# A change to a kernel

A Trainium2 kernel in Tile for eight cores. Each change is traced through the code before it is run; then its result is given, and at the end why.

## The inputs

From the reference program:

~~~python
kernel_name = 'mk_xattn_ffn_d1_seqx_r8_e41e6f'
~~~

The reference program's inputs, by name, type and shape, before any split over the cores:

~~~text
x: bfloat16 [32, 64, 256]
ctx_2048: bfloat16 [32, 64, 256]
L0_ffn_gate_kernel: bfloat16 [256, 8]
L0_ffn_w0_kernel: bfloat16 [8, 256, 512]
L0_ffn_w1_kernel: bfloat16 [8, 256, 512]
L0_ffn_wo_kernel: bfloat16 [8, 512, 256]
~~~

## The kernel

This version passes the check below.

~~~python
import numpy as np
from concourse import mybir, bass
ACT = mybir.ActivationFunctionType
ALU = mybir.AluOpType
BF = mybir.dt.bfloat16
F32 = mybir.dt.float32
I32 = mybir.dt.int32
NE, D, M = 8, 256, 512
NT, NH, C = 2, 16, 64
NWARM = 8
def input_shard_spec():
    m = ("core_a", "core_b", "hbm")
    return {"x": (m, None, None), "ctx_2048": (m, None, None)}
def _consts():
    p = np.arange(128)
    ident = np.eye(128)
    tri = (p[:, None] < p[None, :]).astype(np.float32) - 256.0 * np.eye(128)
    hm = (p[:, None] // 8 == np.arange(NH)[None, :]).astype(np.float32)
    iota = np.broadcast_to(np.arange(C) - 256.0, (128, C))
    ones = np.full((128, 128), 1.0 / D)
    return hm, np.concatenate([ident, tri, iota, ones], axis=1)
def kernel(tc, ins, outs):
    nc = tc.nc
    x, ctx = ins["x"], ins["ctx_2048"]
    gate, w0, w1, wo = (ins["L0_ffn_" + n + "_kernel"] for n in ("gate", "w0", "w1", "wo"))
    out = outs[0]
    import ml_dtypes
    hm_np, k_np = _consts()
    kd = nc.inline_tensor(k_np.astype(ml_dtypes.bfloat16), name="kconst")
    hd = nc.inline_tensor(hm_np.astype(np.float32), name="kheads")
    KW = k_np.shape[1]
    ENG = mybir.EngineType
    with tc.tile_pool(name="cst", bufs=1) as cst, tc.tile_pool(name="wts", bufs=1) as wts, \
            tc.tile_pool(name="act", bufs=1) as act, tc.tile_pool(name="pt", bufs=4) as ptp, \
            tc.tile_pool(name="ps", bufs=3, space=bass.MemoryType.PSUM) as ps, \
            tc.tile_pool(name="po", bufs=1, space=bass.MemoryType.PSUM) as po, \
            tc.tile_pool(name="pm", bufs=1, space=bass.MemoryType.PSUM) as pm:
        xs = act.tile([128, NT, 256], BF, name="xs")
        cs = act.tile([128, NT, 256], BF, name="cs")
        kc = cst.tile([128, KW], BF, name="kc")
        hm = cst.tile([128, NH], F32, name="hm")
        gb = wts.tile([128, 2, NE], BF, name="gb")
        xv = x[:, :, :].flatten_outer_dims().rearrange("(t p) d -> p t d", t=NT)
        cv = ctx[:, :, :].flatten_outer_dims().rearrange("(t p) d -> p t d", t=NT)
        nc.sync.dma_start(out=xs[:, 0], in_=xv[:, 0])
        nc.scalar.dma_start(out=cs[:], in_=cv)
        nc.sync.dma_start(out=hm[:], in_=hd[:, :])
        nc.sync.dma_start(out=xs[:, 1], in_=xv[:, 1])
        nc.sync.dma_start(out=kc[:], in_=kd[:, :])
        nc.sync.dma_start(out=gb[:], in_=gate[:, :].rearrange("(k p) e -> p k e", p=128))
        ident, tri = kc[:, 0:128], kc[:, 128:256]
        iota, ones = kc[:, 256:256 + C], kc[:, 256 + C:384 + C]
        w0s, w1s, wos = [], [], []
        for e in range(NE):
            a = wts.tile([128, 2, M], BF, name=f"w0_{e}")
            b = wts.tile([128, 2, M], BF, name=f"w1_{e}")
            c = wts.tile([128, 4, D], BF, name=f"wo_{e}")
            nc.sync.dma_start(out=a[:], in_=w0[e].rearrange("(k p) m -> p k m", p=128))
            nc.sync.dma_start(out=b[:], in_=w1[e].rearrange("(k p) m -> p k m", p=128))
            nc.sync.dma_start(out=c[:], in_=wo[e].rearrange("(k p) d -> p k d", p=128))
            w0s.append(a), w1s.append(b), wos.append(c)
        warm = cst.tile([128, 512], BF, name="warm")
        e0 = cst.tile([128, 2], F32, name="e0")
        eps = cst.tile([128, 1], F32, name="eps")
        q = act.tile([128, NT, 256], BF, name="q")
        kms = [[act.tile([128, 256], BF, name=f"km{t}_{h}") for h in range(NH)] for t in range(NT)]
        vT = [act.tile([128, 2, NH, 9], BF, name=f"vT{t}") for t in range(NT)]
        xT = [act.tile([128, 2, 128], BF, name=f"xT{t}") for t in range(NT)]
        gh = wts.tile([128, 2, NE], BF, name="gh")
        gl = wts.tile([128, 2, NE], BF, name="gl")
        mv = [act.tile([128, 2], F32, name=f"mv{t}") for t in range(NT)]
        rs = [act.tile([128, 1], F32, name=f"rs{t}") for t in range(NT)]
        x1 = [act.tile([128, 256], F32, name=f"x1_{t}") for t in range(NT)]
        xg = [[act.tile([128, NE, C], BF, name=f"xg{t}{c}") for c in range(2)] for t in range(NT)]
        DT = [act.tile([128, 4, 128], BF, name=f"DT{t}") for t in range(NT)]
        mine = [act.tile([128, 256], BF, name=f"mine{t}") for t in range(NT)]
        every = [act.tile([128, 8, 256], BF, name=f"every{t}") for t in range(NT)]
        V, A, G, PE = nc.vector, nc.scalar, nc.gpsimd, nc.tensor
        def stats(src, dst, tag):
            st = act.tile([128, 6], F32, name="st" + tag)
            V.bn_stats(st[:], src)
            yield
            V.bn_aggr(dst, st[:])
        def rsqrt_steps(dst, var, tag):
            v = act.tile([128, 1], F32, name="v" + tag)
            y = act.tile([128, 1], F32, name="y" + tag)
            z = act.tile([128, 1], F32, name="z" + tag)
            a = act.tile([128, 1], F32, name="a" + tag)
            b = act.tile([128, 1], F32, name="b" + tag)
            V.tensor_scalar(v[:], var, 1e-5, 256.0, ALU.add, ALU.mult)
            yield
            V.tensor_scalar(y[:].bitcast(I32), v[:].bitcast(I32), -0.5, float(0x5F3759DF), ALU.mult, ALU.add)
            yield
            V.scalar_tensor_tensor(a[:], y[:], v[:], y[:], ALU.mult, ALU.mult)
            yield
            V.scalar_tensor_tensor(z[:], a[:], -3.0, y[:], ALU.add, ALU.mult)
            yield
            V.scalar_tensor_tensor(b[:], z[:], v[:], z[:], ALU.mult, ALU.mult)
            yield
            V.scalar_tensor_tensor(dst, b[:], -12.0, z[:], ALU.add, ALU.mult)
        def mkq(t):
            V.tensor_scalar(q[:, t], xs[:, t], mv[t][:, 0:1], rs[t][:], ALU.subtract, ALU.mult)
        def mkkm(t, h, eng=V):
            eng.tensor_scalar_mul(kms[t][h][:], cs[:, t, :], hm[:, h:h + 1])
        def mkT(src, tag):
            tp = (pm if tag == "m" else po).tile([128, NT, 2, 128], BF, name="tp", tag=tag)
            for t in range(NT):
                for c in range(2):
                    PE.transpose(tp[:, t, c, :], src[:, t, c * 128:(c + 1) * 128], ident)
            return tp
        def cpv(tp, t):
            V.tensor_copy(vT[t][:, :, :, 0:8], tp[:, t].rearrange("p c (h e) -> p c h e", e=8))
        def mkgate():
            gm = pm.tile([128, NE], F32, name="gm", tag="m")
            gf = wts.tile([128, 2, NE], F32, name="gf")
            for c in range(2):
                PE.matmul(gm[:], ones, gb[:, c, :], start=c == 0, stop=c == 1)
            V.tensor_tensor(gf[:], gb[:], gm[:].unsqueeze(1).broadcast_to([128, 2, NE]), ALU.subtract)
            V.tensor_copy(gh[:], gf[:])
            V.tensor_tensor(gl[:], gf[:], gh[:], ALU.subtract)
        class Chain:
            def __init__(self, t, ops):
                self.t, self.ops = t, ops
                self.it = self.run()
            def step(self, n=1):
                for _ in range(n):
                    next(self.it, None)
            def run(self):
                t, ops = self.t, self.ops
                rc = act.tile([128, 2, NH], F32, name=f"rc{t}")
                on = act.tile([128, 2, NH, 8], BF, name=f"on{t}")
                V.reciprocal(rc[:], ops[:, :, :, 8])
                V.tensor_tensor(on[:], ops[:, :, :, 0:8],
                                rc[:].unsqueeze(3).broadcast_to([128, 2, NH, 8]), ALU.mult)
                onf = on[:].rearrange("p c h e -> p c (h e)")
                yield "on"
                tpo = pm.tile([128, 256], BF, name="tpo", tag="m")
                for mc in range(2):
                    PE.transpose(tpo[:, mc * 128:(mc + 1) * 128], onf[:, mc], ident)
                V.tensor_tensor(x1[t][:], tpo[:], xs[:, t], ALU.add)
                lg = pm.tile([128, NE], F32, name="lg", tag="m")
                k = 0
                for src in (xT[t][:], onf):
                    for c in range(2):
                        for g in (gh, gl):
                            PE.matmul(lg[:], src[:, c, :], g[:, c, :], start=k == 0, stop=k == 7)
                            k += 1
                L = act.tile([128, NE], F32, name=f"L{t}")
                mx = act.tile([128, 8], F32, name=f"mx{t}")
                mask = act.tile([128, NE], BF, name=f"mask{t}")
                mv2 = act.tile([128, 2], F32, name=f"mv2{t}")
                rs2 = act.tile([128, 1], F32, name=f"rs2{t}")
                xh = act.tile([128, 256], BF, name=f"xh{t}")
                sg = stats(x1[t][:], mv2[:], f"h{t}")
                next(sg)
                V.tensor_copy(L[:], lg[:])
                next(sg, None)
                V.max(mx[:], L[:])
                rq = rsqrt_steps(rs2[:], mv2[:, 1:2], f"h{t}")
                next(rq)
                V.tensor_scalar(mask[:], L[:], mx[:, 1:2], None, ALU.is_ge)
                next(rq)
                yield "mask"
                pp = pm.tile([128, NE], F32, name="pp", tag="m")
                PE.matmul(pp[:], tri, mask[:], start=True, stop=True)
                next(rq)
                next(rq)
                Dm = act.tile([128, NE, C], BF, name=f"D{t}")
                V.tensor_tensor(Dm[:], iota.unsqueeze(1).broadcast_to([128, NE, C]),
                                pp[:].unsqueeze(2).broadcast_to([128, NE, C]), ALU.is_equal)
                next(rq)
                next(rq, None)
                V.tensor_scalar(xh[:], x1[t][:], mv2[:, 0:1], rs2[:], ALU.subtract, ALU.mult)
                dd = act.tile([128, 1], F32, name=f"dd{t}")
                V.scalar_tensor_tensor(dd[:], mx[:, 0:1], mx[:, 1:2], rs2[:], ALU.subtract, ALU.mult)
                yield "xh"
                xp = ps.tile([128, 2, NE, C], F32, name="xp", tag="s")
                for c in range(2):
                    PE.matmul(xp[:, c].rearrange("p e s -> p (e s)"), xh[:, c * 128:(c + 1) * 128],
                              Dm[:].rearrange("p e s -> p (e s)"), start=True, stop=True)
                if t == 0:
                    V.tensor_copy(xg[t][0][:], xp[:, 0])
                else:
                    A.copy(xg[t][0][:], xp[:, 0])
                V.tensor_copy(xg[t][1][:], xp[:, 1])
                yield "xg"
                th = act.tile([128, 1], F32, name=f"th{t}")
                A.activation(th[:], dd[:], ACT.Tanh, scale=0.5)
                c2 = act.tile([128, 1], F32, name=f"c2{t}")
                cw = act.tile([128, NE], F32, name=f"cw{t}")
                V.tensor_scalar(c2[:], th[:], -0.5, 0.5, ALU.mult, ALU.add)
                V.tensor_scalar(cw[:], L[:], mx[:, 0:1], th[:], ALU.is_ge, ALU.mult)
                cwb = act.tile([128, NE], BF, name=f"cwb{t}")
                V.tensor_scalar(cwb[:], cw[:], c2[:], None, ALU.add)
                Dw = act.tile([128, NE, C], BF, name=f"Dw{t}")
                V.tensor_tensor(Dw[:], Dm[:], cwb[:].unsqueeze(2).broadcast_to([128, NE, C]), ALU.mult)
                yield "dw"
                dt_ = pm.tile([128, 4, 128], BF, name="dt_", tag="m")
                for k in range(4):
                    PE.transpose(dt_[:, k], Dw[:, 2 * k:2 * k + 2, :].rearrange("p e s -> p (e s)"), ident)
                A.copy(DT[t][:], dt_[:])
                yield "dt"
        class Moe:
            def __init__(self, t):
                self.t = t
                self.hp, self.its = {}, {}
                self.ysb = [act.tile([128, 256], BF, name=f"ysb{t}{k}") for k in range(4)]
                self.acc = None
            def h(self, k, mcs=range(4)):
                t = self.t
                if k not in self.hp:
                    self.hp[k] = ps.tile([128, 2, 4, 2, C], F32, name="hp", tag="s")
                for wi, ws in ((0, w0s), (1, w1s)):
                    for j in range(2):
                        e = 2 * k + j
                        for mc in mcs:
                            for c in range(2):
                                PE.matmul(self.hp[k][:, wi, mc, j, :], ws[e][:, c, mc * 128:(mc + 1) * 128],
                                          xg[t][c][:, e, :], start=c == 0, stop=c == 1)
            def g(self, k, mcs=range(4)):
                lo, hi = mcs[0], mcs[-1] + 1
                if k not in self.its:
                    self.its[k] = [None] * 4
                si = ptp.tile([128, 4, 2, C], BF, name="si")
                it = ptp.tile([128, 4, 2, C], BF, name="it")
                A.activation(si[:, lo:hi], self.hp[k][:, 0, lo:hi], ACT.Silu)
                V.tensor_tensor(it[:, lo:hi], si[:, lo:hi], self.hp[k][:, 1, lo:hi], ALU.mult)
                for mc in mcs:
                    self.its[k][mc] = it
            def y(self, k, mcs=range(4)):
                if mcs[0] == 0:
                    self.yp = ps.tile([128, 256], F32, name="yp", tag="s")
                for mc in mcs:
                    for j in range(2):
                        PE.matmul(self.yp[j * 64:(j + 1) * 64, :], self.its[k][mc][:, mc, j, :],
                                  wos[2 * k + j][:, mc, :], start=mc == 0, stop=mc == 3)
                if mcs[-1] == 3:
                    A.copy(self.ysb[k][:], self.yp[:])
            def s(self, k):
                if self.acc is None:
                    self.acc = po.tile([128, 256], F32, name="acc", tag="o")
                PE.matmul(self.acc[:], DT[self.t][:, k, :], self.ysb[k][:], start=k == 0, stop=k == 3)
            def fin(self):
                V.tensor_tensor(mine[self.t][:], x1[self.t][:], self.acc[:], ALU.add)
        ops_t, pts = {}, {}
        def S(i):
            t, g = divmod(i, 8)
            sp = ps.tile([128, 2, 2, 256], F32, name="sp", tag="s")
            for j in range(2):
                h = 2 * g + j
                for c in range(2):
                    PE.matmul(sp[:, j, c, :], kms[t][h][:, c * 128:(c + 1) * 128], q[:, t, :],
                              start=True, stop=True)
            pt = ptp.tile([128, 2, 2, 256], BF, name="pt")
            A.activation(pt[:], sp[:], ACT.Exp, scale=8.0 ** -0.5)
            pts[i] = pt
        def AV(i):
            t, g = divmod(i, 8)
            if g == 0:
                ops_t[t] = po.tile([128, 2, NH, 9], F32, name="ops", tag="o")
            for j in range(2):
                h = 2 * g + j
                for mc in range(2):
                    for c in range(2):
                        PE.matmul(ops_t[t][:, mc, h, :], pts[i][:, j, c, mc * 128:(mc + 1) * 128],
                                  vT[t][:, c, h, :], start=c == 0, stop=c == 1)
        with tc.collective(replica_groups=[list(range(8))], shared_outs=[e[:] for e in every], sems=2) as cc:
            with tc.manual_schedule(engines={ENG.PE, ENG.Activation, ENG.DVE}):
                V.memset(warm[:], 0.0)
                V.memset(e0[:], 1.0)
                V.memset(eps[:], 1e-5)
                G.memset(vT[0][:], 1.0)
                G.memset(vT[1][:], 1.0)
                A.activation(e0[:, 0:1], e0[:, 1:2], ACT.Sqrt)
                wp = pm.tile([128, 512], F32, name="wp", tag="m")
                for i in range(NWARM):
                    PE.matmul(wp[:], warm[:, 0:128], warm[:], start=True, stop=True)
                s0 = stats(xs[:, 0], mv[0][:], "q0")
                next(s0), next(s0, None)
                A.activation(rs[0][:], mv[0][:, 1:2], ACT.Sqrt, bias=eps[:])
                A.activation(e0[:, 0:1], e0[:, 1:2], ACT.Exp)
                tv = mkT(cs, "m")
                tx = mkT(xs, "o")
                mkkm(0, 0)
                V.reciprocal(rs[0][:], rs[0][:])
                mkkm(0, 1)
                mkq(0)
                s1 = stats(xs[:, 1], mv[1][:], "q1")
                mkkm(0, 2), mkkm(0, 3)
                cpv(tv, 0)
                for h in range(8, 16):
                    mkkm(1, h, G)
                S(0)
                S(1)
                V.tensor_copy(xT[0][:], tx[:, 0])
                V.tensor_copy(xT[1][:], tx[:, 1])
                next(s1)
                mkkm(0, 4)
                next(s1, None)
                mkkm(0, 5)
                cpv(tv, 1)
                r1 = rsqrt_steps(rs[1][:], mv[1][:, 1:2], "q1")
                for h in range(6, 16):
                    mkkm(0, h)
                    next(r1, None)
                mkq(1)
                for i in range(2, 5):
                    S(i)
                    AV(i - 2)
                mkgate()
                for h in range(8):
                    mkkm(1, h)
                for i in range(5, 10):
                    S(i)
                    AV(i - 2)
                c0 = Chain(0, ops_t[0])
                m0, m1 = Moe(0), Moe(1)
                c0.step()
                S(10)
                AV(8)
                S(11)
                c0.step()
                AV(9)
                S(12)
                AV(10)
                c0.step()
                S(13)
                AV(11)
                S(14)
                AV(12)
                c0.step()
                S(15)
                AV(13)
                A.activation(e0[:, 0:1], e0[:, 1:2], ACT.Silu)
                c0.step()
                m0.h(0)
                AV(14)
                AV(15)
                c1 = Chain(1, ops_t[1])
                c1.step()
                m0.h(1)
                m0.g(0)
                c1.step()
                c0.step()
                m0.h(2)
                m0.y(0)
                m0.g(1)
                c1.step()
                m0.h(3)
                m0.y(1)
                m0.s(0)
                c1.step()
                m0.g(2)
                m0.y(2)
                m0.s(1)
                m0.g(3)
                c1.step()
                m1.h(0)
                m0.y(3)
                m0.s(2)
                c1.step()
                m1.g(0)
                m1.h(1)
                m0.s(3)
                m0.fin()
                m1.g(1)
                m1.y(0)
                m1.h(2)
                m1.g(2)
                m1.y(1)
                m1.s(0)
                m1.h(3, [0, 1])
                m1.g(3, [0, 1])
                m1.h(3, [2, 3])
                m1.g(3, [2, 3])
                m1.y(2)
                m1.s(1)
                m1.y(3, [0, 1])
                m1.s(2)
                m1.y(3, [2, 3])
                m1.s(3)
                m1.fin()
            ov = out[:, :, :].flatten_outer_dims().rearrange("(r t p) d -> p t r d", t=NT, p=128)
            for t in range(NT):
                cc.remote_dma_broadcast_einops(every[t][:], mine[t][:], remote_sem=cc.sems[t],
                                               repeat="R P F -> S P R F")
            for t in range(NT):
                cc.wait_inc(cc.sems[t], 16, acquire=[every[t][:]])
                nc.sync.dma_start(out=ov[:, t], in_=every[t][:])
~~~

## The check

Each version is built for the chip and then run in the instruction-level simulator with its race detector on. The run must end, and the outputs must be finite and agree with the reference within bounds. A version can fail by a data race, a semaphore race, a deadlock, NaN or inf, wrong values, a read of memory that it has not written, or a refusal by the build. The simulator fills memory that was never written with NaN and refuses most reads of bytes that still belong to an earlier tile. Tile gives a tile its slot at its first write; tiles of one tag take their slots in the order in which the code first writes them, while other ready work may be reordered; a deadlock over slots is found when the kernel is built.

## Change 1, to the kernel above

~~~diff
--- before.py
+++ after.py
@@ -70,7 +70,7 @@
         gl = wts.tile([128, 2, NE], BF, name="gl")
         mv = [act.tile([128, 2], F32, name=f"mv{t}") for t in range(NT)]
         rs = [act.tile([128, 1], F32, name=f"rs{t}") for t in range(NT)]
-        x1 = [act.tile([128, 256], F32, name=f"x1_{t}") for t in range(NT)]
+        x1 = act.tile([128, 256], F32, name="x1_0")
         xg = [[act.tile([128, NE, C], BF, name=f"xg{t}{c}") for c in range(2)] for t in range(NT)]
         DT = [act.tile([128, 4, 128], BF, name=f"DT{t}") for t in range(NT)]
         mine = [act.tile([128, 256], BF, name=f"mine{t}") for t in range(NT)]
@@ -121,127 +121,166 @@
         class Chain:
             def __init__(self, t, ops):
                 self.t, self.ops = t, ops
-                self.it = self.run()
-            def step(self, n=1):
-                for _ in range(n):
-                    next(self.it, None)
-            def run(self):
+            def norm(self):
                 t, ops = self.t, self.ops
                 rc = act.tile([128, 2, NH], F32, name=f"rc{t}")
                 on = act.tile([128, 2, NH, 8], BF, name=f"on{t}")
                 V.reciprocal(rc[:], ops[:, :, :, 8])
                 V.tensor_tensor(on[:], ops[:, :, :, 0:8],
                                 rc[:].unsqueeze(3).broadcast_to([128, 2, NH, 8]), ALU.mult)
-                onf = on[:].rearrange("p c h e -> p c (h e)")
-                yield "on"
-                tpo = pm.tile([128, 256], BF, name="tpo", tag="m")
+                self.onf = on[:].rearrange("p c h e -> p c (h e)")
+            def resid(self):
+                t = self.t
+                if t == 1:
+                    self.acc = po.tile([128, 256], F32, name="acc1", tag="o")
+                    tgt = self.acc
+                else:
+                    tgt = pm.tile([128, 256], F32, name="xps", tag="m")
                 for mc in range(2):
-                    PE.transpose(tpo[:, mc * 128:(mc + 1) * 128], onf[:, mc], ident)
-                V.tensor_tensor(x1[t][:], tpo[:], xs[:, t], ALU.add)
-                lg = pm.tile([128, NE], F32, name="lg", tag="m")
+                    o = tgt[:, mc * 128:(mc + 1) * 128]
+                    PE.matmul(o, xT[t][:, mc], ident, start=True, stop=False)
+                    PE.matmul(o, self.onf[:, mc], ident, start=False, stop=True)
+                if t == 0:
+                    V.tensor_copy(x1[:], tgt[:])
+                    self.x1 = x1[:]
+                else:
+                    self.x1 = tgt[:]
+            def logit(self):
+                t = self.t
+                self.lg = pm.tile([128, NE], F32, name="lg", tag="m")
                 k = 0
-                for src in (xT[t][:], onf):
+                for src in (xT[t][:], self.onf):
                     for c in range(2):
                         for g in (gh, gl):
-                            PE.matmul(lg[:], src[:, c, :], g[:, c, :], start=k == 0, stop=k == 7)
+                            PE.matmul(self.lg[:], src[:, c, :], g[:, c, :], start=k == 0, stop=k == 7)
                             k += 1
-                L = act.tile([128, NE], F32, name=f"L{t}")
-                mx = act.tile([128, 8], F32, name=f"mx{t}")
-                mask = act.tile([128, NE], BF, name=f"mask{t}")
-                mv2 = act.tile([128, 2], F32, name=f"mv2{t}")
-                rs2 = act.tile([128, 1], F32, name=f"rs2{t}")
-                xh = act.tile([128, 256], BF, name=f"xh{t}")
-                sg = stats(x1[t][:], mv2[:], f"h{t}")
+            def top2(self):
+                t = self.t
+                self.L = act.tile([128, NE], F32, name=f"L{t}")
+                self.mx = act.tile([128, 8], F32, name=f"mx{t}")
+                self.mask = act.tile([128, NE], BF, name=f"mask{t}")
+                self.mv2 = act.tile([128, 2], F32, name=f"mv2{t}")
+                self.rs2 = act.tile([128, 1], F32, name=f"rs2{t}")
+                sg = stats(self.x1, self.mv2[:], f"h{t}")
                 next(sg)
-                V.tensor_copy(L[:], lg[:])
+                V.tensor_copy(self.L[:], self.lg[:])
                 next(sg, None)
-                V.max(mx[:], L[:])
-                rq = rsqrt_steps(rs2[:], mv2[:, 1:2], f"h{t}")
-                next(rq)
-                V.tensor_scalar(mask[:], L[:], mx[:, 1:2], None, ALU.is_ge)
-                next(rq)
-                yield "mask"
-                pp = pm.tile([128, NE], F32, name="pp", tag="m")
-                PE.matmul(pp[:], tri, mask[:], start=True, stop=True)
-                next(rq)
-                next(rq)
-                Dm = act.tile([128, NE, C], BF, name=f"D{t}")
-                V.tensor_tensor(Dm[:], iota.unsqueeze(1).broadcast_to([128, NE, C]),
-                                pp[:].unsqueeze(2).broadcast_to([128, NE, C]), ALU.is_equal)
-                next(rq)
-                next(rq, None)
-                V.tensor_scalar(xh[:], x1[t][:], mv2[:, 0:1], rs2[:], ALU.subtract, ALU.mult)
-                dd = act.tile([128, 1], F32, name=f"dd{t}")
-                V.scalar_tensor_tensor(dd[:], mx[:, 0:1], mx[:, 1:2], rs2[:], ALU.subtract, ALU.mult)
-                yield "xh"
+                V.max(self.mx[:], self.L[:])
+                self.rq = rsqrt_steps(self.rs2[:], self.mv2[:, 1:2], f"h{t}")
+                next(self.rq)
+                V.tensor_scalar(self.mask[:], self.L[:], self.mx[:, 1:2], None, ALU.is_ge)
+                next(self.rq)
+            def rank(self):
+                self.pp = pm.tile([128, NE], F32, name="pp", tag="m")
+                PE.matmul(self.pp[:], tri, self.mask[:], start=True, stop=True)
+            def onehot(self):
+                t = self.t
+                next(self.rq)
+                self.Dm = act.tile([128, NE, C], BF, name=f"D{t}")
+                V.tensor_tensor(self.Dm[:], iota.unsqueeze(1).broadcast_to([128, NE, C]),
+                                self.pp[:].unsqueeze(2).broadcast_to([128, NE, C]), ALU.is_equal)
+                next(self.rq)
+            def xhat(self):
+                t = self.t
+                next(self.rq)
+                next(self.rq, None)
+                self.xh = act.tile([128, 256], BF, name=f"xh{t}")
+                V.tensor_scalar(self.xh[:], self.x1, self.mv2[:, 0:1], self.rs2[:], ALU.subtract, ALU.mult)
+                self.dd = act.tile([128, 1], F32, name=f"dd{t}")
+                V.scalar_tensor_tensor(self.dd[:], self.mx[:, 0:1], self.mx[:, 1:2], self.rs2[:],
+                                       ALU.subtract, ALU.mult)
+            def gather(self):
+                t = self.t
                 xp = ps.tile([128, 2, NE, C], F32, name="xp", tag="s")
                 for c in range(2):
-                    PE.matmul(xp[:, c].rearrange("p e s -> p (e s)"), xh[:, c * 128:(c + 1) * 128],
-                              Dm[:].rearrange("p e s -> p (e s)"), start=True, stop=True)
+                    PE.matmul(xp[:, c].rearrange("p e s -> p (e s)"), self.xh[:, c * 128:(c + 1) * 128],
+                              self.Dm[:].rearrange("p e s -> p (e s)"), start=True, stop=True)
                 if t == 0:
                     V.tensor_copy(xg[t][0][:], xp[:, 0])
                 else:
                     A.copy(xg[t][0][:], xp[:, 0])
                 V.tensor_copy(xg[t][1][:], xp[:, 1])
-                yield "xg"
+            def weight(self):
+                t = self.t
                 th = act.tile([128, 1], F32, name=f"th{t}")
-                A.activation(th[:], dd[:], ACT.Tanh, scale=0.5)
+                A.activation(th[:], self.dd[:], ACT.Tanh, scale=0.5)
+                self.th = th
+            def weight2(self):
+                t, th = self.t, self.th
                 c2 = act.tile([128, 1], F32, name=f"c2{t}")
                 cw = act.tile([128, NE], F32, name=f"cw{t}")
                 V.tensor_scalar(c2[:], th[:], -0.5, 0.5, ALU.mult, ALU.add)
-                V.tensor_scalar(cw[:], L[:], mx[:, 0:1], th[:], ALU.is_ge, ALU.mult)
+                V.tensor_scalar(cw[:], self.L[:], self.mx[:, 0:1], th[:], ALU.is_ge, ALU.mult)
                 cwb = act.tile([128, NE], BF, name=f"cwb{t}")
                 V.tensor_scalar(cwb[:], cw[:], c2[:], None, ALU.add)
-                Dw = act.tile([128, NE, C], BF, name=f"Dw{t}")
-                V.tensor_tensor(Dw[:], Dm[:], cwb[:].unsqueeze(2).broadcast_to([128, NE, C]), ALU.mult)
-                yield "dw"
+                self.Dw = act.tile([128, NE, C], BF, name=f"Dw{t}")
+                V.tensor_tensor(self.Dw[:], self.Dm[:], cwb[:].unsqueeze(2).broadcast_to([128, NE, C]), ALU.mult)
+            def dtr(self):
+                t = self.t
                 dt_ = pm.tile([128, 4, 128], BF, name="dt_", tag="m")
                 for k in range(4):
-                    PE.transpose(dt_[:, k], Dw[:, 2 * k:2 * k + 2, :].rearrange("p e s -> p (e s)"), ident)
+                    PE.transpose(dt_[:, k], self.Dw[:, 2 * k:2 * k + 2, :].rearrange("p e s -> p (e s)"), ident)
                 A.copy(DT[t][:], dt_[:])
-                yield "dt"
         class Moe:
             def __init__(self, t):
                 self.t = t
                 self.hp, self.its = {}, {}
                 self.ysb = [act.tile([128, 256], BF, name=f"ysb{t}{k}") for k in range(4)]
-                self.acc = None
-            def h(self, k, mcs=range(4)):
+                self.acc = self.post = None
+            def h(self, k, hs=(0, 1)):
                 t = self.t
                 if k not in self.hp:
-                    self.hp[k] = ps.tile([128, 2, 4, 2, C], F32, name="hp", tag="s")
-                for wi, ws in ((0, w0s), (1, w1s)):
-                    for j in range(2):
-                        e = 2 * k + j
-                        for mc in mcs:
-                            for c in range(2):
-                                PE.matmul(self.hp[k][:, wi, mc, j, :], ws[e][:, c, mc * 128:(mc + 1) * 128],
-                                          xg[t][c][:, e, :], start=c == 0, stop=c == 1)
-            def g(self, k, mcs=range(4)):
-                lo, hi = mcs[0], mcs[-1] + 1
-                if k not in self.its:
-                    self.its[k] = [None] * 4
-                si = ptp.tile([128, 4, 2, C], BF, name="si")
-                it = ptp.tile([128, 4, 2, C], BF, name="it")
-                A.activation(si[:, lo:hi], self.hp[k][:, 0, lo:hi], ACT.Silu)
-                V.tensor_tensor(it[:, lo:hi], si[:, lo:hi], self.hp[k][:, 1, lo:hi], ALU.mult)
-                for mc in mcs:
-                    self.its[k][mc] = it
-            def y(self, k, mcs=range(4)):
-                if mcs[0] == 0:
-                    self.yp = ps.tile([128, 256], F32, name="yp", tag="s")
-                for mc in mcs:
-                    for j in range(2):
-                        PE.matmul(self.yp[j * 64:(j + 1) * 64, :], self.its[k][mc][:, mc, j, :],
-                                  wos[2 * k + j][:, mc, :], start=mc == 0, stop=mc == 3)
-                if mcs[-1] == 3:
-                    A.copy(self.ysb[k][:], self.yp[:])
+                    self.hp[k] = ps.tile([128, 2, 2, 2, 2, C], F32, name="hp", tag="s")
+                for b in hs:
+                    for wi, ws in ((0, w0s), (1, w1s)):
+                        for j in range(2):
+                            e = 2 * k + j
+                            for mm in range(2):
+                                mc = 2 * b + mm
+                                for c in range(2):
+                                    PE.matmul(self.hp[k][:, b, wi, mm, j, :], ws[e][:, c, mc * 128:(mc + 1) * 128],
+                                              xg[t][c][:, e, :], start=c == 0, stop=c == 1)
+            def gs(self, k, hs=(0, 1)):
+                self.its.setdefault(k, {})
+                si = ptp.tile([128, 2, 2, 2, C], BF, name="si")
+                lo, hi = hs[0], hs[-1] + 1
+                A.activation(si[:, lo:hi], self.hp[k][:, lo:hi, 0], ACT.Silu)
+                for b in hs:
+                    self.its[k][b] = (si, None)
+            def gm(self, k, hs=(0, 1)):
+                si = self.its[k][hs[0]][0]
+                it = ptp.tile([128, 2, 2, 2, C], BF, name="it")
+                lo, hi = hs[0], hs[-1] + 1
+                V.tensor_tensor(it[:, lo:hi], si[:, lo:hi], self.hp[k][:, lo:hi, 1], ALU.mult)
+                for b in hs:
+                    self.its[k][b] = (si, it)
+            def g(self, k, hs=(0, 1)):
+                self.gs(k, hs)
+                self.gm(k, hs)
+            def y(self, k, hs=(0, 1)):
+                if self.post is None:
+                    self.post = ps.tile([128, 2, 512], F32, name="post", tag="s")
+                yp = self.post[:, 0, 0:256]
+                for b in hs:
+                    for mm in range(2):
+                        mc = 2 * b + mm
+                        for j in range(2):
+                            PE.matmul(yp[j * 64:(j + 1) * 64, :], self.its[k][b][1][:, b, mm, j, :],
+                                      wos[2 * k + j][:, mc, :], start=mc == 0, stop=mc == 3)
+                if hs[-1] == 1:
+                    A.copy(self.ysb[k][:], yp)
             def s(self, k):
+                first = False
                 if self.acc is None:
-                    self.acc = po.tile([128, 256], F32, name="acc", tag="o")
-                PE.matmul(self.acc[:], DT[self.t][:, k, :], self.ysb[k][:], start=k == 0, stop=k == 3)
+                    first = True
+                    self.acc = self.post[:, 1, 0:256] if self.t == 0 else ch1.acc[:]
+                PE.matmul(self.acc, DT[self.t][:, k, :], self.ysb[k][:], start=first and self.t == 0, stop=k == 3,
+                          skip_group_check=self.t == 1)
             def fin(self):
-                V.tensor_tensor(mine[self.t][:], x1[self.t][:], self.acc[:], ALU.add)
+                if self.t == 0:
+                    V.tensor_tensor(mine[0][:], x1[:], self.acc, ALU.add)
+                else:
+                    V.tensor_copy(mine[1][:], self.acc)
         ops_t, pts = {}, {}
         def S(i):
             t, g = divmod(i, 8)
@@ -313,71 +352,86 @@
                 for i in range(5, 10):
                     S(i)
                     AV(i - 2)
-                c0 = Chain(0, ops_t[0])
+                ch0 = Chain(0, ops_t[0])
                 m0, m1 = Moe(0), Moe(1)
-                c0.step()
+                ch0.norm()
                 S(10)
                 AV(8)
+                ch0.resid()
                 S(11)
-                c0.step()
                 AV(9)
+                ch0.logit()
+                ch0.top2()
                 S(12)
+                ch0.rank()
+                ch0.onehot()
                 AV(10)
-                c0.step()
+                ch0.xhat()
                 S(13)
                 AV(11)
                 S(14)
                 AV(12)
-                c0.step()
+                ch0.gather()
+                ch0.weight()
+                ch0.weight2()
                 S(15)
                 AV(13)
                 A.activation(e0[:, 0:1], e0[:, 1:2], ACT.Silu)
-                c0.step()
+                AV(14)
                 m0.h(0)
-                AV(14)
                 AV(15)
-                c1 = Chain(1, ops_t[1])
-                c1.step()
+                ch1 = Chain(1, ops_t[1])
+                ch1.norm()
+                m0.gs(0)
                 m0.h(1)
-                m0.g(0)
-                c1.step()
-                c0.step()
+                ch1.resid()
+                ch1.logit()
                 m0.h(2)
+                m0.gs(1)
+                ch1.top2()
+                m0.gm(0)
+                ch1.rank()
+                ch0.dtr()
                 m0.y(0)
-                m0.g(1)
-                c1.step()
+                ch1.onehot()
+                m0.gm(1)
+                ch1.xhat()
+                m0.gs(2)
                 m0.h(3)
+                m0.s(0)
                 m0.y(1)
-                m0.s(0)
-                c1.step()
-                m0.g(2)
+                ch1.gather()
+                m0.gm(2)
+                m0.gs(3)
+                ch1.weight()
+                m0.s(1)
                 m0.y(2)
-                m0.s(1)
-                m0.g(3)
-                c1.step()
+                m0.gm(3)
+                ch1.weight2()
                 m1.h(0)
+                m0.s(2)
                 m0.y(3)
-                m0.s(2)
-                c1.step()
-                m1.g(0)
-                m1.h(1)
+                m1.gs(0)
+                m1.gm(0)
                 m0.s(3)
                 m0.fin()
+                ch1.dtr()
+                m1.h(1)
                 m1.g(1)
                 m1.y(0)
                 m1.h(2)
                 m1.g(2)
+                m1.s(0)
                 m1.y(1)
-                m1.s(0)
-                m1.h(3, [0, 1])
-                m1.g(3, [0, 1])
-                m1.h(3, [2, 3])
-                m1.g(3, [2, 3])
+                m1.h(3, [0])
+                m1.g(3, [0])
+                m1.h(3, [1])
+                m1.g(3, [1])
+                m1.s(1)
                 m1.y(2)
-                m1.s(1)
-                m1.y(3, [0, 1])
                 m1.s(2)
-                m1.y(3, [2, 3])
+                m1.y(3, [0])
+                m1.y(3, [1])
                 m1.s(3)
                 m1.fin()
             ov = out[:, :, :].flatten_outer_dims().rearrange("(r t p) d -> p t r d", t=NT, p=128)
~~~

### Trace

1. Hunks in diff order.
 - `x1` becomes one SBUF tile, used by t=0 only.
 - `Chain` becomes methods. The residual is now matmuls into `xps` (tag "m") for t=0 or `acc1` (pool `po`, tag "o") for t=1.
 - `Moe.h` uses the layout `[128,2,2,2,2,C]`; `g` splits into `gs` (ACT) and `gm` (DVE).
 - `y` and `s` share one tile `post` `[128,2,512]` (tag "s") per t; for t=1, `s` adds into `ch1.acc`, with `start` always False.
 - `fin` for t=1 is a copy from PSUM.
 - The call order at the bottom is rewritten.

2. PSUM space. `sp`, `xp` and `hp` hold 1024 fp32 = 4096 B = 2 banks each. `post` is 2·512·4 = 4096 B, also 2 banks. Tag "s" with 3 slots takes 6 banks, "o" takes 1 (`acc1` is 1024 B), and "m" takes 1 (`xps` is 1024 B). The total is 8 of 8 banks, so it fits.

3. Layout of `hp`. Index `[b, wi, mm, j, :]` gives each bank `b` 2·2·2·64 = 512 fp32. `gs` reads `[lo:hi, 0]` and `gm` reads `[lo:hi, 1]`, with matching `si`/`it` shapes of `[·,2,2,C]`. `y` reads `its[k][b][1][:, b, mm, j, :]`. In the split calls `m1.h(3,[0])`, `m1.g(3,[0])`, block 0 is stored with its own `it`, and block 1 later with another. Every read element is written before it is read.

4. Names. `ch1` is read inside `Moe.s` only when t is 1, and is a local of the enclosing function assigned before `m1.s(0)`. `self.onf`, `self.lg`, `self.rq`, `self.Dm` and `self.th` are each set in an earlier-called method. Both `self.rq` generators run to their end: two `next` in `top2`, two in `onehot`, two in `xhat`, six in all, and the last line writes `dst` at the sixth.

5. Operand legality. `bn_stats` and `tensor_scalar` for t=1 read fp32 PSUM on VectorE, one tensor input, which is allowed. `m0.fin` reads `x1` in SBUF and `acc` in PSUM, one PSUM input only. The residual uses bf16 operands and fp32 output; no transpose dtype question arises.

6. Tag "m", one slot. `ch1.rank()` writes `pp`, then `ch0.dtr()` wants the slot for `dt_`, while `pp`'s reader `ch1.onehot()` stands later in the code. Is that a cycle? On DVE, `gm(0)` precedes `onehot` and needs `gs(0)` and `hp0`, both already issued without needing `dt_`. So DVE reaches `onehot`, `pp` is freed, and PE goes on. ACT's copy to `DT[0]` waits meanwhile, but `gs(0)` and `gs(1)` are ahead of it. This closes.

7. Tag "o". `ops_t[1]` is last read by `ch1.norm()`, which comes before `ch1.resid()` writes `acc1`. `ch0.norm()` likewise precedes `AV(8)`, the first write of `ops_t[1]`. No cycle there.

8. Tag "s", three slots, first writes in code order: `S(13)`, `S(14)`, `xp` of t=0, `S(15)`, `hp0`, `hp1`, `hp2`, `post` (t=0), `hp3`, `xp` of t=1, `hp` of m1, and so on. The `sp` tiles are freed by Exp and `xp` of t=0 by its two DVE copies, all issued before `m0.h(2)`. After `m0.h(2)` the slots hold `hp0`, `hp1`, `hp2`.

9. `m0.y(0)` first writes `post`. Its slot is that of `hp0`, freed by `m0.gm(0)`, which stands earlier in the code. `post` is read last by `m0.fin()` through `self.acc = self.post[:, 1, 0:256]`, so it stays until then. `m0.h(3)` needs another slot: `hp1` is freed by `m0.gm(1)`, which stands before it. Live now: `post`, `hp3`, `hp2`.

10. Then the code runs `m0.s(0)`, `m0.y(1)`, `ch1.gather()`, `m0.gm(2)`, `m0.gs(3)` and, further on, `m0.gm(3)`. In `gather`, `xp` needs a fourth tile of the tag. Does any of the three go free earlier?
 - `hp2` is read by `m0.gm(2)`: `self.hp[k][:, lo:hi, 1]`. That stands after `gather`.
 - `hp3` is read by `gs(3)` and `gm(3)`, also after.
 - `post` is read by `fin`, far after.
 The old code freed each `yp` by `A.copy(self.ysb[k][:], self.yp[:])`, so `yp1` gave its slot to `xp`; the new `post` removes that release.

11. Could DVE run `gm(2)` first? The block is `tc.manual_schedule(engines={ENG.PE, ENG.Activation, ENG.DVE})`, which lists DVE, and its name and arguments read as keeping the code's order on those engines. In that order `V.tensor_copy(xg[t][1][:], xp[:, 1])` precedes `gm(2)`. The copy waits for the `xp` matmuls, they wait for a slot, and the nearest slot waits for `gm(2)` behind the copy. This is a closed loop. The body of `manual_schedule` is not printed; if it let `gm(2)` overtake, this loop would open.

12. Accumulation in `acc1`, checked as a second place. In `resid` for t=1, mc=0 issues `start=True` on columns 0–127, then mc=1 issues `start=True` on columns 128–255 of the same bank and partitions. The Trainium skill's PSUM page says a first matmul clears the written bits of the whole 2 KiB bank in its quadrants. So bits for columns 0–127 are clear after mc=1, though the data stay and `xhat` reads them correctly.

13. `m1.s(0)` then writes all 256 columns with `start=first and self.t == 0`, which is False. Columns 128–255 add onto the residual; columns 0–127 overwrite it. `skip_group_check` does not alter the bits. `mine[1]` would lack the residual in half its columns: finite wrong values, on any run that reaches there. For t=0, `s(0)` has start True in bank 1 of `post`, and `y` starts in bank 0, so those do not disturb each other.

14. Weighing. Two faults stand: the slot cycle of steps 9–11 over tag "s", and the lost residual of steps 12–13. The cycle is met first, since slots are assigned at the build, before any value is computed. With PE, ACT and DVE kept in code order, it should occur on every schedule. The forecast is a deadlock over the slots of `ps`, with wrong values as the fallback if DVE work could be reordered.

Verdict before the run: it deadlocks (chance of passing: 3 in 100).

### Result

The version deadlocked.

~~~text
concourse.bass_interp.DeadlockException: Deadlock detected!
Tile xp_857 (needed by I-858, InstMatmult from kernel.py::196) is waiting for a slot of tag 's' of pool 'ps' (bufs=3); all of that tag's slots are held by hp_727, hp_814, post_790.
If the tiles on a line above must be live at the same time, raise bufs= for their tag or give some of them another tag.
Core 0, ins I-859, InstMatmult from kernel.py::196 deadlocked waiting for instruction I-858, InstMatmult from kernel.py::196 to start in instruction I-859
Core 0, ins I-860, InstTensorCopy from kernel.py::201 deadlocked waiting for instruction I-859, InstMatmult from kernel.py::196 to complete in instruction I-860
Core 0, ins I-860, InstTensorCopy from kernel.py::201 deadlocked waiting for instruction I-858, InstMatmult from kernel.py::196 to complete in instruction I-860
Core 0, ins I-861, InstTensorCopy from kernel.py::202 deadlocked waiting for instruction I-860, InstTensorCopy from kernel.py::201 to complete in instruction I-861
Core 0, ins I-861, InstTensorCopy from kernel.py::202 deadlocked waiting for instruction I-859, InstMatmult from kernel.py::196 to complete in instruction I-861
Core 0, ins I-861, InstTensorCopy from kernel.py::202 deadlocked waiting for instruction I-858, InstMatmult from kernel.py::196 to complete in instruction I-861
Core 0, ins I-863, InstTensorTensor from kernel.py::254 deadlocked waiting for instruction I-861, InstTensorCopy from kernel.py::202 to start in instruction I-863
Core 0, ins I-865, InstActivation from kernel.py::247 deadlocked waiting for instruction I-860, InstTensorCopy from kernel.py::201 to start in instruction I-865
Core 0, ins I-867, InstActivation from kernel.py::206 deadlocked waiting for instruction I-865, InstActivation from kernel.py::247 to start in instruction I-867
Core 0, ins I-868, InstMatmult from kernel.py::277 deadlocked waiting for instruction I-859, InstMatmu
~~~

## Trying a fix

Steps 9–11 hold: xp_857, first written by I-858 in `ch1.gather()`, finds tag 's' full with hp_727, hp_814 and post_790, while `m0.gm(2)` stands behind the copies I-860 and I-861. Steps 12–13 hold too: `acc1` loses its written bits. The repair needs an earlier `gm(2)` and one opening matmul.

~~~diff
--- before.py
+++ after.py
@@ -61,4 +61,5 @@
             w0s.append(a), w1s.append(b), wos.append(c)
         warm = cst.tile([128, 512], BF, name="warm")
+        idw = cst.tile([128, 384], BF, name="idw")
         e0 = cst.tile([128, 2], F32, name="e0")
         eps = cst.tile([128, 1], F32, name="eps")
@@ -138,7 +139,7 @@
                     tgt = pm.tile([128, 256], F32, name="xps", tag="m")
                 for mc in range(2):
-                    o = tgt[:, mc * 128:(mc + 1) * 128]
-                    PE.matmul(o, xT[t][:, mc], ident, start=True, stop=False)
-                    PE.matmul(o, self.onf[:, mc], ident, start=False, stop=True)
+                    wide = idw[:, 128 - mc * 128:384 - mc * 128]
+                    PE.matmul(tgt[:], xT[t][:, mc], wide, start=mc == 0, stop=False)
+                    PE.matmul(tgt[:], self.onf[:, mc], wide, start=False, stop=mc == 1)
                 if t == 0:
                     V.tensor_copy(x1[:], tgt[:])
@@ -311,4 +312,5 @@
                 G.memset(vT[0][:], 1.0)
                 G.memset(vT[1][:], 1.0)
+                G.memset(idw[:], 0.0)
                 A.activation(e0[:, 0:1], e0[:, 1:2], ACT.Sqrt)
                 wp = pm.tile([128, 512], F32, name="wp", tag="m")
@@ -330,4 +332,5 @@
                 for h in range(8, 16):
                     mkkm(1, h, G)
+                G.tensor_copy(idw[:, 128:256], ident)
                 S(0)
                 S(1)
@@ -401,6 +404,6 @@
                 m0.s(0)
                 m0.y(1)
+                m0.gm(2)
                 ch1.gather()
-                m0.gm(2)
                 m0.gs(3)
                 ch1.weight()
~~~

`m0.gm(2)` needs only `hp2` and the earlier `gs(2)`, so `xp` gets that slot; `gm(3)` then precedes `m1.h(0)`. The zero-padded identity lets four residual matmuls cover all 256 columns in one group, leaving every written bit set for `m1.s(0)`. SBUF grows by 768 bytes per partition and PSUM by nothing. The risk left is the group handling of `m1.s`, which adds after the residual group has stopped. Chance of passing: 85 in 100.

The patched version passed the check.

The run confirms that the two repairs together, the moved `m0.gm(2)` and the 256-column residual group, pass; neither was tested alone, and the patched version was not run on a chip. The patch cures the fault. It gives up the chance for `gather` to go ahead of `gm(2)` on DVE, and adds a 768-byte `idw` tile with a Pool memset and copy. The residual matmuls now stream 256 columns each instead of 128.

## Why change 1 failed

The deciding rule comes from the check's text and the message: a tile takes its slot at its first write, a slot of tag 's' returns only after its tile's last reader, and the listed engines keep code order. Before the change each `yp` gave its slot back at `A.copy(self.ysb[k][:], self.yp[:])`.

The second fault has its own rule, from the PSUM page of the Trainium skill: a first matmul clears the written bits of its whole bank in the quadrants it writes, and a later matmul without that flag overwrites where a bit is clear. Before the change the residual was added by VectorE from `x1[t]` in SBUF, so no written bit mattered to it.

On a chip. The build stops while the instructions are being ordered, so no program exists and nothing reaches a chip.

The trace in hindsight. The forecast before the run was right. Steps 9 to 11 decided it, and they hold. Step 11 rested on the unseen body of `manual_schedule`; the message settles that doubt, since I-863 waits for I-861 "to start".

Steps 12 and 13 named a second fault, the second `start=True` in the bank of `acc1`. The failing version never reached `m1.s(0)`, so no run showed it by itself; it rests on the rule for written bits. The patched version lacks it: each residual matmul covers all 256 columns and only the first has `start=True`, so all their bits are set when `m1.s(0)` adds.

To carry over. When a change merges short-lived tiles of a tag into one long-lived tile, list the live tiles at each later first write of that tag. Check that the last reads which free one of their slots can run without that write: neither they nor anything ahead of them on their in-order engines may wait for it. Such a read may stand later in the code, as `ch1.onehot()` does after `ch0.dtr()` in step 6. When a later matmul is to add onto a PSUM tile, check that no `start=True` in the same bank and quadrants came after the last write of the columns it adds to.
